# A change to a kernel

A Trainium2 kernel in Tile for eight cores. Each change is traced through the code before it is run; then its result is given, and at the end why.

## The inputs

From the reference program:

~~~python
kernel_name = 'mk_decoder_postln_d1_seqx_r8_ddc8bf'
~~~

The reference program's inputs, by name, type and shape, before any split over the cores:

~~~text
x: bfloat16 [4, 512, 128]
ctx_1024: bfloat16 [4, 77, 128]
L0_attn_W_qkv: bfloat16 [384, 128]
L0_attn_W_o: bfloat16 [128, 128]
L0_xattn_Wq: bfloat16 [128, 128]
L0_xattn_bq: bfloat16 [128]
L0_xattn_Wk: bfloat16 [128, 128]
L0_xattn_bk: bfloat16 [128]
L0_xattn_Wv: bfloat16 [128, 128]
L0_xattn_bv: bfloat16 [128]
L0_xattn_Wo: bfloat16 [128, 128]
L0_xattn_bo: bfloat16 [128]
L0_ffn_Wg: bfloat16 [128, 8]
L0_ffn_W1: bfloat16 [8, 128, 512]
L0_ffn_b1: bfloat16 [8, 512]
L0_ffn_W2: bfloat16 [8, 512, 128]
L0_ffn_b2: bfloat16 [8, 128]
~~~

## The kernel

This version passes the check below. Lines that stand in the diff are not repeated here, as marked.

~~~python
import contextlib
import numpy as np
import concourse.bass as bass
from concourse import mybir
BF = mybir.dt.bfloat16
F32 = mybir.dt.float32
I32 = mybir.dt.int32
ACTF = mybir.ActivationFunctionType
# ... lines 9 to 14 stand in the diff
EPS = 1e-5
BLKS = ((0, 3), (1, 2))
GROUP = [list(range(8))]
def input_shard_spec():
    return {
        "x": (("core_a", "core_b"), None, None),
        "ctx_1024": (("core_a", "core_b"), None, None),
    }
def _tables():
    import ml_dtypes
    slopes = np.array([(2.0 ** -0.5) ** (i + 1) for i in range(H)])
    pos = np.arange(128)
    tab = np.zeros((128, 3 * 128 + 4 * 32))
    tab[:, 0:128] = np.eye(128)
    tab[:, 128:256] = np.eye(128) - 1.0 / 128
    tab[:, 256:384] = pos[:, None] <= pos[None, :]
    for kb in range(4):
        blk = np.ones((128, H, 2))
        blk[:, :, 0] = np.exp(-slopes[None, :] * (kb * 128 + pos)[:, None])
        tab[:, 384 + kb * 32:416 + kb * 32] = blk.reshape(128, 32)
    tabf = np.zeros((128, 128 + 8))
    tabf[:, 0:128] = np.eye(128)
    for j in range(4):
        tabf[:, 128 + j] = ((pos % 32) // 8 == j) * HD ** -0.5
    for row in range(16):
        r, j = row // 2, row % 2
        tabf[row, 132] = 4 * (r // 2) + BLKS[r % 2][j]
    return np.ascontiguousarray(tab).astype(ml_dtypes.bfloat16), tabf.astype(np.float32)
def kernel(tc, ins, outs):
    nc = tc.nc
    out = outs[0]
    tab_np, tabf_np = _tables()
    tab_d = nc.inline_tensor(tab_np, name="tab")
    tabf_d = nc.inline_tensor(tabf_np, name="tabf")
    with contextlib.ExitStack() as es:
        cst = es.enter_context(tc.tile_pool(name="cst", bufs=1))
        wk = es.enter_context(tc.tile_pool(name="wk", bufs=2))
# ... lines 52 to 84 stand in the diff
        bvb = cst.tile([SK, D], BF, name="bvb")
        nc.sync.dma_start(out=bvb[:], in_=ins["L0_xattn_bv"][:].unsqueeze(0).to_broadcast([SK, D]))
# ... lines 87 to 92 stand in the diff
        nc.sync.dma_start(out=wg[:], in_=ins["L0_ffn_Wg"][:, :])
        for q in range(2):
            nc.sync.dma_start(
# ... lines 96 to 102 stand in the diff
        t_i = cst.tile([128, 1], I32, name="t_i")
        nc.vector.tensor_scalar(out=t_i[:], in0=pid_i[:], scalar1=1, scalar2=None, op0=ALU.bitwise_and)
# ... lines 105 to 115 stand in the diff
        nc.gpsimd.memset(ones[:], 1.0)
        onesd = cst.tile([128, 128], BF, name="onesd")
        nc.gpsimd.memset(onesd[:], 1.0 / 128)
        nonesd = cst.tile([128, 128], BF, name="nonesd")
        nc.gpsimd.memset(nonesd[:], -1.0 / 128)
        mhalf = cst.tile([128, 2], F32, name="mhalf")
# ... lines 122 to 142 stand in the diff
        for i, (ct_, add) in enumerate(((-1.0, 0.0), (-3.0, 3.0))):
            a = cst.tile([16, 1], F32, name=f"ordA{i}")
            nc.gpsimd.tensor_scalar(out=a[:], in0=tc_[0:16, :], scalar1=ct_, scalar2=add, op0=ALU.mult, op1=ALU.add)
            b = cst.tile([16, 1], F32, name=f"ordB{i}")
# ... lines 147 to 251 stand in the diff
            nc.vector.tensor_tensor(
# ... lines 253 to 270 stand in the diff
            nc.vector.tensor_scalar(
                out=junk[:], in0=sl, scalar1=1e-13, scalar2=0.0, op0=ALU.is_ge, op1=ALU.add, accum_out=good[:, i, n:n + 1]
            )
            nc.vector.tensor_scalar(
# ... lines 275 to 404 stand in the diff
        ez = cst.tile([128, 2, 8], F32, name="ez")
        nc.vector.scalar_tensor_tensor(out=ez[:], in0=th[:], scalar=1.0, in1=thn[:], op0=ALU.add, op1=ALU.mult)
        z = cst.tile([128, 2, 1], F32, name="z")
        nc.vector.reduce_sum(out=z[:], in_=ez[:], axis=AX.X)
        s2 = cst.tile([128, 2, 1], F32, name="s2")
        nc.vector.tensor_tensor(out=s2[:], in0=ez[:, :, 0:1], in1=ez[:, :, 1:2], op=ALU.add)
        den = cst.tile([128, 2, 1], F32, name="den")
        nc.vector.scalar_tensor_tensor(out=den[:], in0=z[:], scalar=1e-9, in1=s2[:], op0=ALU.mult, op1=ALU.add)
        nc.vector.reciprocal(out=den[:], in_=den[:])
        wts = cst.tile([128, 2, 2], F32, name="wts")
        nc.vector.tensor_tensor(out=wts[:], in0=ez[:, :, 0:2], in1=den[:].to_broadcast([128, 2, 2]), op=ALU.mult)
        wo = cst.tile([128, 2, 2, 8], F32, name="wo")
        nc.vector.tensor_tensor(
# ... lines 418 to 424 stand in the diff
            mm(cp[:, i, 0:16], pre[:, i, :], call[:, 0:16], start=False)
        mm(cp[:, 2, 0:17], ones[0:16, :], call[:], start=False)
        tot1 = cst.tile([128, 1, E], F32, name="tot1")
        nc.vector.tensor_scalar(out=tot1[:], in0=cp[:, 2:3, 0:8], scalar1=CAP, scalar2=None, op0=ALU.min)
        p2 = cst.tile([128, 2, 2, 8], F32, name="p2")
        nc.vector.tensor_copy(out=p2[:, :, 0, :], in_=cp[:, 0:2, 0:8])
        nc.vector.tensor_tensor(
            out=p2[:, :, 1, :], in0=cp[:, 0:2, 8:16], in1=tot1[:].to_broadcast([128, 2, 8]), op=ALU.add
        )
        kw = cst.tile([128, 2, 2, 8], F32, name="kw")
        nc.vector.scalar_tensor_tensor(out=kw[:], in0=p2[:], scalar=CAP, in1=wo[:], op0=ALU.is_le, op1=ALU.mult)
# ... lines 436 to 496 stand in the diff
~~~

## The check

Each version is built for the chip and then run in the instruction-level simulator with its race detector on. The run must end, and the outputs must be finite and agree with the reference within bounds. A version can fail by a data race, a semaphore race, a deadlock, NaN or inf, wrong values, a read of memory that it has not written, or a refusal by the build. The simulator fills memory that was never written with NaN and refuses most reads of bytes that still belong to an earlier tile. Tile gives a tile its slot at its first write; tiles of one tag take their slots in the order in which the code first writes them, while other ready work may be reordered; a deadlock over slots is found when the kernel is built. The race detector takes semaphore waits and drains, with what follows from them, as order. Queue order serves between TensorE's matmuls and transposes, except in the row-tile case below; on another engine it does not order a compute instruction's write after an earlier compute instruction's read, whatever the distance. It also counts as data races, when nothing orders them, two engines on one PSUM bank and 32-partition quadrant, reads included; two matmuls from different row tiles of one tiling mode into one bank and quadrant; and two Pool instructions in which different Q7 cores both read or both write the same 16 partitions, the cores being counted from each operand's start partition. A wait on an engine's compute instruction covers its earlier compute instructions. Most reads of SBUF or PSUM bytes last written under another tensor's name are refused, padding included.

## Change 1, to the kernel above

~~~diff
--- before.py
+++ after.py
@@ -9,6 +9,7 @@
 ALU = mybir.AluOpType
 AX = mybir.AxisListType
 PSUM = bass.MemoryType.PSUM
+ET = mybir.EngineType
 H, HD, D, E, HID = 16, 8, 128, 8, 512
 SK = 77
 CAP = 256.0
@@ -52,33 +53,34 @@
         pp = es.enter_context(tc.tile_pool(name="pp", bufs=4))
         ps_sc = es.enter_context(tc.tile_pool(name="ps_sc", bufs=2, space=PSUM))
         ps_b = es.enter_context(tc.tile_pool(name="ps_b", bufs=1, space=PSUM))
-        ps_f = es.enter_context(tc.tile_pool(name="ps_f", bufs=2, space=PSUM))
-        def fbank(shape, dt=F32, name="f"):
-            return ps_f.tile(shape, dt, name=name, tag="f")
+        ps_f = es.enter_context(tc.tile_pool(name="ps_f", bufs=1, space=PSUM))
+        def fbank(tag, shape, dt=F32, name="f"):
+            return ps_f.tile(shape, dt, name=name, tag=tag)
         def mm(o, lhsT, rhs, start=True, stop=True):
             nc.tensor.matmul(o, lhsT=lhsT, rhs=rhs, start=start, stop=stop, skip_group_check=True)
+        es.enter_context(tc.manual_schedule(engines={ET.PE, ET.Activation, ET.DVE, ET.SP}))
+        nc.scalar.preload_act_table_set("natural_log_exp_and_others")
+        ident_t = cst.tile([128, 128], BF, name="ident")
+        ident = ident_t[:]
+        nc.gpsimd.memset(ident, 1.0)
+        nc.gpsimd.affine_select(
+            out=ident, in_=ident, pattern=[[1, 128]], compare_op=ALU.is_equal, fill=0.0, base=0, channel_multiplier=-1
+        )
         pid_i = cst.tile([128, 1], I32, name="pid_i")
-        pidt = nc.partition_id_tensor
-        nc.sync.dma_start(out=pid_i[:], in_=pidt[:, :].bitcast(I32).to_broadcast([128, 1]))
-        tab = cst.tile([128, 512], BF, name="tab")
-        nc.scalar.dma_start(out=tab[:], in_=tab_d[:, :])
+        nc.sync.dma_start(out=pid_i[:], in_=nc.partition_id_tensor[:, :].bitcast(I32).to_broadcast([128, 1]))
         xs = cst.tile([128, 4, D], BF, name="xs")
         nc.sync.dma_start(out=xs[:], in_=ins["x"][:, :, :].rearrange("b (s p) d -> p (b s) d", p=128))
         wqkv = cst.tile([128, 3, D], BF, name="wqkv")
-        nc.scalar.dma_start(out=wqkv[:], in_=ins["L0_attn_W_qkv"][:, :].rearrange("(s p) d -> p s d", p=128))
+        nc.scalar.dma_start(out=wqkv[:], in_=ins["L0_attn_W_qkv"][:, :].rearrange("(p s) d -> p s d", s=3))
         tabf = cst.tile([128, 136], F32, name="tabf")
-        nc.sync.dma_start(out=tabf[:], in_=tabf_d[:, :])
+        nc.scalar.dma_start(out=tabf[:], in_=tabf_d[:, :])
+        tab = cst.tile([128, 512], BF, name="tab")
+        nc.sync.dma_start(out=tab[:], in_=tab_d[:, :])
         wx = cst.tile([128, 5, D], BF, name="wx")
         for i, n in enumerate(("L0_attn_W_o", "L0_xattn_Wo", "L0_xattn_Wk", "L0_xattn_Wv", "L0_xattn_Wq")):
             nc.gpsimd.dma_start(out=wx[:, i, :], in_=ins[n][:, :])
         cx = cst.tile([SK, D], BF, name="cx")
         nc.sync.dma_start(out=cx[:], in_=ins["ctx_1024"][:, :, :].rearrange("b s d -> (b s) d"))
-        w1 = cst.tile([128, E, HID], BF, name="w1")
-        w2 = cst.tile([128, E, 4, D], BF, name="w2")
-        for q in range(2):
-            nc.sync.dma_start(
-                out=w1[:, 4 * q:4 * q + 4, :], in_=ins["L0_ffn_W1"][4 * q:4 * q + 4, :, :].rearrange("e d h -> d e h")
-            )
         bcol = cst.tile([128, 3], BF, name="bcol")
         for i, n in enumerate(("L0_xattn_bq", "L0_xattn_bk", "L0_xattn_bo")):
             nc.sync.dma_start(out=bcol[:, i:i + 1], in_=ins[n][:].unsqueeze(1))
@@ -87,6 +89,12 @@
         b1t = cst.tile([128, HID], BF, name="b1t")
         nc.gpsimd.memset(b1t[:], 0.0)
         nc.sync.dma_start(out=b1t[0:E, :], in_=ins["L0_ffn_b1"][:, :])
+        w1 = cst.tile([128, E, HID], BF, name="w1")
+        w2 = cst.tile([128, E, 4, D], BF, name="w2")
+        for q in range(2):
+            nc.sync.dma_start(
+                out=w1[:, 4 * q:4 * q + 4, :], in_=ins["L0_ffn_W1"][4 * q:4 * q + 4, :, :].rearrange("e d h -> d e h")
+            )
         b2t = cst.tile([E, D], BF, name="b2t")
         nc.sync.dma_start(out=b2t[:], in_=ins["L0_ffn_b2"][:, :])
         wg = cst.tile([128, E], BF, name="wg")
@@ -96,7 +104,7 @@
                 out=w2[:, 4 * q:4 * q + 4, :, :],
                 in_=ins["L0_ffn_W2"][4 * q:4 * q + 4, :, :].rearrange("e (p c) d -> p e c d", p=128),
             )
-        ident, cmat, tri = tab[:, 0:128], tab[:, 128:256], tab[:, 256:384]
+        cmat, tri = tab[:, 128:256], tab[:, 256:384]
         walibi = tab[:, 384:512].rearrange("p (k h c) -> p k h c", k=4, c=2)
         identf = tabf[:, 0:128]
         hmask = [tabf[:, 128 + j:129 + j] for j in range(4)]
@@ -105,11 +113,11 @@
         tc_ = cst.tile([128, 1], F32, name="tcol")
         nc.vector.tensor_copy(out=tc_[:], in_=t_i[:])
         ncol = cst.tile([128, 1], F32, name="ncol")
-        nc.vector.tensor_scalar(out=ncol[:], in0=tc_[:], scalar1=-1.0, scalar2=1.0, op0=ALU.mult, op1=ALU.add)
+        nc.vector.tensor_scalar(out=ncol[:], in0=t_i[:], scalar1=-1.0, scalar2=1.0, op0=ALU.mult, op1=ALU.add)
+        idN = cst.tile([128, 128], BF, name="idN")
+        nc.vector.tensor_scalar(out=idN[:], in0=ident, scalar1=ncol[:], scalar2=None, op0=ALU.mult)
         idT = cst.tile([128, 128], BF, name="idT")
         nc.vector.tensor_scalar(out=idT[:], in0=ident, scalar1=tc_[:], scalar2=None, op0=ALU.mult)
-        idN = cst.tile([128, 128], BF, name="idN")
-        nc.vector.tensor_scalar(out=idN[:], in0=ident, scalar1=ncol[:], scalar2=None, op0=ALU.mult)
         zeros = cst.tile([128, 128], BF, name="zeros")
         nc.gpsimd.memset(zeros[:], 0.0)
         ones = cst.tile([128, 128], BF, name="ones")
@@ -122,21 +130,31 @@
         nc.gpsimd.memset(mhalf[:], -0.5)
         epsc = cst.tile([128, 1], F32, name="epsc")
         nc.gpsimd.memset(epsc[:], EPS)
-        warm = cst.tile([128, 1], F32, name="warm")
-        nc.scalar.activation(out=warm[:], in_=epsc[:], func=ACTF.Ln)
-        nc.scalar.activation(out=warm[:], in_=epsc[:], func=ACTF.Exp)
+        def pmul(o, src, col):
+            nc.gpsimd.tensor_scalar(out=o, in0=src, scalar1=col, scalar2=0.0, op0=ALU.mult, op1=ALU.add)
         masks = cst.tile([128, 2, 128], BF, name="masks")
-        nc.gpsimd.tensor_scalar(out=masks[:, 0, :], in0=tri, scalar1=tc_[:], scalar2=None, op0=ALU.max)
-        nc.gpsimd.tensor_scalar(out=masks[:, 1, :], in0=tri, scalar1=ncol[:], scalar2=None, op0=ALU.max)
+        antit = cst.tile([128, 128], BF, name="antit")
+        nc.gpsimd.tensor_scalar(out=antit[:], in0=tri, scalar1=-1.0, scalar2=1.0, op0=ALU.mult, op1=ALU.add)
+        pmul(masks[:, 0, :], antit[:], tc_[:])
+        nc.gpsimd.tensor_tensor(out=masks[:, 0, :], in0=masks[:, 0, :], in1=tri, op=ALU.add)
         wt = cst.tile([128, 5, H, 2], BF, name="wt")
         nc.gpsimd.tensor_copy(out=wt[:, 0:2], in_=walibi[:, 0:2])
-        nc.gpsimd.tensor_scalar(out=wt[:, 2], in0=walibi[:, 1], scalar1=tc_[:], scalar2=None, op0=ALU.mult)
-        nc.gpsimd.tensor_scalar(out=wt[:, 3], in0=walibi[:, 2], scalar1=ncol[:], scalar2=None, op0=ALU.mult)
+        va = cst.tile([128, 5, H, HD + 2], BF, name="va")
+        nc.gpsimd.tensor_copy(out=va[:, 0, :, HD:HD + 2], in_=wt[:, 0])
+        pmul(wt[:, 2], walibi[:, 1], tc_[:])
+        pmul(wt[:, 3], walibi[:, 2], ncol[:])
+        pmul(masks[:, 1, :], antit[:], ncol[:])
+        nc.gpsimd.tensor_tensor(out=masks[:, 1, :], in0=masks[:, 1, :], in1=tri, op=ALU.add)
         wa = cst.tile([128, H, 2], BF, name="wa")
-        nc.gpsimd.tensor_scalar(out=wa[:], in0=walibi[:, 2], scalar1=tc_[:], scalar2=None, op0=ALU.mult)
+        pmul(wa[:], walibi[:, 2], tc_[:])
         wb = cst.tile([128, H, 2], BF, name="wb")
-        nc.gpsimd.tensor_scalar(out=wb[:], in0=walibi[:, 3], scalar1=ncol[:], scalar2=None, op0=ALU.mult)
+        pmul(wb[:], walibi[:, 3], ncol[:])
         nc.gpsimd.tensor_tensor(out=wt[:, 4], in0=wa[:], in1=wb[:], op=ALU.add)
+        nc.gpsimd.tensor_copy(out=va[:, 1:5, :, HD:HD + 2], in_=wt[:, 1:5])
+        bcf = cst.tile([128, 3], F32, name="bcf")
+        nc.gpsimd.tensor_copy(out=bcf[:, 0:2], in_=bcol[:, 0:2])
+        vx = cst.tile([SK, H, HD + 1], BF, name="vx")
+        nc.gpsimd.memset(vx[:, :, HD:HD + 1], 1.0)
         pidf = cst.tile([16, 1], F32, name="pidf")
         nc.gpsimd.tensor_copy(out=pidf[:], in_=pid_i[0:16, :])
         pre = cst.tile([16, 2, 128], BF, name="pre")
@@ -147,105 +165,86 @@
             nc.gpsimd.tensor_scalar(out=b[:], in0=pidf[:], scalar1=2.0, scalar2=a[:], op0=ALU.mult, op1=ALU.add)
             m1 = cst.tile([16, 1], F32, name=f"ordM{i}")
             nc.gpsimd.tensor_scalar(out=m1[:], in0=tabf[0:16, 132:133], scalar1=b[:], scalar2=None, op0=ALU.is_lt)
-            nc.gpsimd.tensor_scalar(out=pre[:, i, :], in0=ones[0:16, :], scalar1=m1[:], scalar2=None, op0=ALU.mult)
+            pmul(pre[:, i, :], ones[0:16, :], m1[:])
+        wgf = cst.tile([128, E], F32, name="wgf")
+        nc.gpsimd.tensor_copy(out=wgf[:], in_=wg[:])
+        sel = cst.tile([128, 2, 2], BF, name="sel")
+        nc.gpsimd.memset(sel[:], 0.0)
+        nc.gpsimd.memset(sel[:, 0, 0:1], 1.0)
+        nc.gpsimd.memset(sel[:, 1, 1:2], 1.0)
+        nc.gpsimd.tensor_scalar(
+            out=b1t[0:E, :], in0=b1t[0:E, :], scalar1=1.0 / 128, scalar2=0.0, op0=ALU.mult, op1=ALU.add
+        )
         xT = cst.tile([128, 6, 128], BF, name="xT")
         wT = cst.tile([128, 3, 128], BF, name="wT")
-        tpw = fbank([128, 3, 128], name="tpw")
-        for i in range(3):
-            mm(tpw[:, i, :], wqkv[:, i, :], ident, start=(i == 0))
-        nc.scalar.copy(out=wT[:], in_=tpw[:])
         xa = ps_sc.tile([128, 2, 512], F32, name="xa", tag="sc")
         SEL = (
             (0, 0, ((0, ident),)),
-            (0, 1, ((2, idN), (1, idT))),
-            (1, 0, ((0, idN), (1, idT))),
-            (1, 1, ((3, idN), (1, idT))),
+            (1, 0, ((0, idN[:]), (1, idT[:]))),
+            (0, 1, ((2, idN[:]), (1, idT[:]))),
+            (1, 1, ((3, idN[:]), (1, idT[:]))),
             (1, 2, ((1, ident),)),
-            (1, 3, ((3, idN), (2, idT))),
+            (1, 3, ((3, idN[:]), (2, idT[:]))),
         )
-        for bank, col, terms in SEL:
+        for bank_, col, terms in SEL[0:4]:
             for n, (s, idm) in enumerate(terms):
-                mm(xa[:, bank, col * 128:(col + 1) * 128], xs[:, s, :], idm[:] if idm is not ident else ident,
-                   start=(col == 0 and n == 0), stop=True)
+                mm(xa[:, bank_, col * 128:(col + 1) * 128], xs[:, s, :], idm, start=(col == 0 and n == 0))
         nc.vector.tensor_copy(out=xT[:, 0:2, :].rearrange("p s q -> p (s q)"), in_=xa[:, 0, 0:256])
         nc.scalar.copy(out=xT[:, 2:4, :].rearrange("p s q -> p (s q)"), in_=xa[:, 1, 0:256])
-        nc.vector.tensor_copy(out=xT[:, 4:6, :].rearrange("p s q -> p (s q)"), in_=xa[:, 1, 256:512])
-        qk = ps_sc.tile([128, 2, 512], F32, name="qk", tag="sc")
+        tpw = fbank("fA", [128, 3, 128], name="tpw")
+        tpv = tpw[:].rearrange("d s q -> d (s q)").rearrange("d (p s) -> d s p", s=3)
+        for i in range(3):
+            mm(tpv[:, i, :], wqkv[:, i, :], ident, start=(i == 0))
+        nc.vector.tensor_copy(out=wT[:, 0:2, :], in_=tpw[:, 0:2, :])
+        xb = ps_b.tile([128, 512], F32, name="xb", tag="bk0")
+        for col, (s, idm) in ((0, (1, ident)), (1, (3, idN[:])), (1, (2, idT[:]))):
+            mm(xb[:, col * 128:(col + 1) * 128], xs[:, s, :], idm, start=(col == 0))
         qbd = cst.tile([128, 3, 4, 128], BF, name="qbd")
         kT = cst.tile([128, 4, 128], BF, name="kT")
-        mm(qk[:, 0, 0:256], wT[:, 0, :], xT[:, 2:4, :])
-        mm(qk[:, 1, 0:256], wT[:, 1, :], xT[:, 0:2, :])
-        def qmask(eng, lo, n, j, src):
-            o = qbd[:, lo:lo + n, j, :]
+        qk = ps_sc.tile([128, 2, 512], F32, name="qk", tag="sc")
+        kb_ = ps_b.tile([128, 512], F32, name="kb", tag="bk1")
+        mm(kb_[:, 0:256], wT[:, 1, :], xT[:, 0:2, :])
+        for n in range(2):
+            mm(qk[:, n, 0:256], wT[:, 0, :], xT[:, 2:4, :])
+        def qmask(eng, slot, j):
+            o, src = qbd[:, slot, j, :], qk[:, eng, slot * 128:(slot + 1) * 128]
             if eng == 0:
                 nc.scalar.activation(out=o, in_=src, func=ACTF.Copy, scale=hmask[j])
             else:
                 nc.vector.tensor_scalar(out=o, in0=src, scalar1=hmask[j], scalar2=None, op0=ALU.mult)
-        qsrc = qk[:, 0, 0:256].rearrange("p (s q) -> p s q", s=2)
-        qmask(0, 0, 2, 0, qsrc)
-        nc.vector.tensor_copy(out=kT[:, 0:2, :].rearrange("p s q -> p (s q)"), in_=qk[:, 1, 0:256])
-        qmask(1, 0, 2, 1, qsrc)
-        qmask(0, 0, 2, 2, qsrc)
-        qmask(1, 0, 2, 3, qsrc)
-        mm(qk[:, 0, 256:384], wT[:, 0, :], xT[:, 5, :], start=False)
-        mm(qk[:, 1, 256:512], wT[:, 1, :], xT[:, 4:6, :], start=False)
-        vp = fbank([128, 4, H, HD], name="vp")
-        for n, s in enumerate((0, 1, 4, 5)):
-            mm(vp[:, n], xT[:, s, :], wT[:, 2, :], start=(n == 0))
-        va = cst.tile([128, 5, H, HD + 2], BF, name="va")
-        nc.gpsimd.tensor_copy(out=va[:, :, :, HD:HD + 2], in_=wt[:])
+        nc.vector.tensor_copy(out=kT[:, 0:2, :].rearrange("p s q -> p (s q)"), in_=kb_[:, 0:256])
+        for j in range(2):
+            qmask(0, 0, j)
+            qmask(1, 0, 2 + j)
+        nc.scalar.copy(out=wT[:, 2, :], in_=tpw[:, 2, :])
+        for j in range(2):
+            qmask(0, 1, j)
+            qmask(1, 1, 2 + j)
         def scale_v(s5, s):
             nc.vector.tensor_tensor(
                 out=va[:, s5, :, 0:HD], in0=vp[:, s], in1=wt[:, s5, :, 0:1].to_broadcast([128, H, HD]), op=ALU.mult
             )
-        scale_v(0, 0)
-        scale_v(2, 1)
-        qsrc = qk[:, 0, 256:384].unsqueeze(1)
-        for j in range(4):
-            qmask(1, 2, 1, j, qsrc)
-        nc.vector.tensor_copy(out=kT[:, 2:4, :].rearrange("p s q -> p (s q)"), in_=qk[:, 1, 256:512])
-        scale_v(3, 1)
-        scale_v(4, 3)
-        scale_v(1, 2)
-        wxT = cst.tile([128, 5, 128], BF, name="wxT")
-        tx = fbank([128, 4, 128], name="tx")
-        for i in range(4):
-            mm(tx[:, i, :], wx[:, i, :], cmat if i < 2 else ident, start=(i == 0))
-        nc.vector.tensor_copy(out=wxT[:, 0:4, :], in_=tx[:])
-        woT, woxT, wkxT, wvxT, wqxT = (wxT[:, i, :] for i in range(5))
-        tx2 = fbank([128, 512], name="tx2")
-        mm(tx2[:, 0:128], wx[:, 4, :], ident)
-        mm(tx2[:, 128:128 + SK], cx[:], ident[0:SK, 0:SK], start=False)
-        bcf = cst.tile([128, 3], F32, name="bcf")
-        mm(tx2[:, 256:257], cmat, bcol[:, 2:3], start=False)
-        nc.vector.tensor_copy(out=wqxT, in_=tx2[:, 0:128])
-        cT = cst.tile([128, SK], BF, name="cT")
-        nc.vector.tensor_copy(out=cT[:], in_=tx2[:, 128:128 + SK])
-        nc.vector.tensor_copy(out=bcf[:, 2:3], in_=tx2[:, 256:257])
-        nc.gpsimd.tensor_copy(out=bcf[:, 0:2], in_=bcol[:, 0:2])
-        kv = fbank([128, 512], name="kv")
-        mm(kv[:, 0:SK], wkxT, cT[:])
-        mm(kv[0:SK, 128:256], cT[:], wvxT, start=False)
-        kx0 = cst.tile([128, SK], BF, name="kx0")
-        nc.vector.tensor_scalar(out=kx0[:], in0=kv[:, 0:SK], scalar1=bcf[:, 1:2], scalar2=None, op0=ALU.add)
-        kbd = cst.tile([128, 4, SK], BF, name="kbd")
-        for j in range(4):
-            nc.gpsimd.tensor_scalar(out=kbd[:, j, :], in0=kx0[:], scalar1=hmask[j], scalar2=None, op0=ALU.mult)
-        vx = cst.tile([SK, H, HD + 1], BF, name="vx")
-        nc.gpsimd.memset(vx[:, :, HD:HD + 1], 1.0)
-        nc.vector.tensor_tensor(
-            out=vx[:, :, 0:HD], in0=kv[0:SK, 128:256].rearrange("p (h d) -> p h d", h=H),
-            in1=bvb[:].rearrange("p (h d) -> p h d", h=H), op=ALU.add,
-        )
+        def late_setup():
+            nc.vector.tensor_copy(out=xT[:, 4:6, :].rearrange("p s q -> p (s q)"), in_=xb[:, 0:256])
+            for n in range(2):
+                mm(qk[:, n, 256:384], wT[:, 0, :], xT[:, 5, :], start=False)
+            nc.vector.tensor_copy(out=wT[:, 2, :], in_=tpw[:, 2, :])
+            mm(kb_[:, 256:512], wT[:, 1, :], xT[:, 4:6, :], start=False)
+            for n, s in enumerate((0, 1, 4, 5)):
+                mm(vp[:, n], xT[:, s, :], wT[:, 2, :], start=(n == 0))
+        vp = fbank("fB", [128, 4, H, HD], name="vp")
         def bank(i, width):
             t = ps_b.tile([128, 512], F32, name=f"bk{i}", tag=f"bk{i}")
-            return t[:, 0:H * width].rearrange("p (h c) -> p h c", h=H), t[:, 160:288], t[:, 288:416]
+            return t[:, 0:H * width].rearrange("p (h c) -> p h c", h=H), t[:, 160:288], t[:, 288:416], t[:, 416:424]
         good = cst.tile([128, 2, 4], F32, name="good")
         x1r = [cst.tile([128, 128], F32, name=f"x1r{i}") for i in range(2)]
-        x2f = [cst.tile([128, 128], F32, name=f"x2f{i}") for i in range(2)]
         u = cst.tile([128, 2, 128], BF, name="u")
         acc = [cst.tile([128, D], F32, name=f"acc{i}") for i in range(2)]
-        def project(pvt, ca, cb, wo, resid):
+        qx = [cst.tile([128, 128], BF, name=f"qx{i}") for i in range(2)]
+        lg = cst.tile([128, 2, E], F32, name="lg")
+        banks = [None, None]
+        def heads_out(i):
+            pvt, ca, cb, _ = banks[i]
             rl = wk.tile([128, H, 1], F32, name="rl")
             nc.vector.reciprocal(out=rl[:], in_=pvt[:, :, HD:HD + 1])
             at = wk.tile([128, H, HD], BF, name="at")
@@ -253,18 +252,6 @@
                 out=at[:], in0=pvt[:, :, 0:HD], in1=rl[:].to_broadcast([128, H, HD]), op=ALU.mult
             )
             mm(cb, at[:].rearrange("p h d -> p (h d)"), ident)
-            aT = wk.tile([128, 128], BF, name="aT")
-            nc.vector.tensor_copy(out=aT[:], in_=cb)
-            mm(ca, resid[0], resid[1], stop=False)
-            mm(ca, wo, aT[:], start=False)
-        def rstd(ca, cb):
-            sq = wk.tile([128, 128], BF, name="sq")
-            nc.scalar.activation(out=sq[:], in_=ca, func=ACTF.Square)
-            mm(cb, onesd[:], sq[:])
-            r = wk.tile([128, 128], F32, name="r")
-            nc.scalar.activation(out=r[:], in_=cb, func=ACTF.Ln, bias=epsc[:])
-            nc.scalar.activation(out=r[:], in_=r[:], func=ACTF.Exp, scale=-0.5)
-            return r
         def guard(pvt, lo, hi, i, n):
             sl = pvt[:, :, lo:hi]
             junk = wk.tile([128, H, hi - lo], BF, name="junk")
@@ -275,130 +262,292 @@
                 out=junk[:], in0=sl, scalar1=1e13, scalar2=0.0, op0=ALU.is_le, op1=ALU.add,
                 accum_out=good[:, i, n + 1:n + 2],
             )
-        banks = [bank(i, HD + 2) for i in range(2)]
-        for i in range(2):
-            mm(banks[i][0], zeros[:], va[:, 0], stop=False)
-        def self_slot(ks, qs, mk, vs):
-            for gp in range(2):
-                sc = ps_sc.tile([128, 2, 512], F32, name="sc", tag="sc")
-                for gi in range(2):
-                    g = gp * 2 + gi
-                    r = slice(32 * g, 32 * g + 32)
+        def chain1(i):
+            pvt, ca, cb, _ = banks[i]
+            heads_out(i)
+            mm(ca, cmat, xT[:, 2 if i == 0 else 5, :], stop=False)
+            yield
+            aT = wk.tile([128, 128], BF, name="aT")
+            nc.vector.tensor_copy(out=aT[:], in_=cb)
+            mm(ca, woT, aT[:], start=False)
+            yield
+            sq = wk.tile([128, 128], BF, name="sq")
+            nc.scalar.activation(out=sq[:], in_=ca, func=ACTF.Square)
+            mm(cb, onesd[:], sq[:])
+            caf = wk.tile([128, 128], BF, name="caf")
+            nc.vector.tensor_copy(out=caf[:], in_=ca)
+            yield
+            r = wk.tile([128, 128], F32, name="r")
+            nc.scalar.activation(out=r[:], in_=cb, func=ACTF.Ln, bias=epsc[:])
+            mm(cb, wqxT, caf[:])
+            nc.scalar.activation(out=r[:], in_=r[:], func=ACTF.Exp, scale=-0.5)
+            yield
+            q = wk.tile([128, 128], F32, name="q")
+            nc.vector.tensor_tensor(out=q[:], in0=cb, in1=r[:], op=ALU.mult)
+            nc.vector.tensor_scalar(out=qx[i][:], in0=q[:], scalar1=bcf[:, 0:1], scalar2=None, op0=ALU.add)
+            yield
+            nc.vector.tensor_tensor(out=x1r[i][:], in0=ca, in1=r[:], op=ALU.mult)
+            nc.gpsimd.tensor_scalar(
+                out=x1r[i][:], in0=x1r[i][:], scalar1=1.0, scalar2=bcf[:, 2:3], op0=ALU.mult, op1=ALU.add
+            )
+            guard(pvt, HD, HD + 2, i, 0)
+        def chain2(i):
+            pvt, ca, cb, lgp = banks[i]
+            heads_out(i)
+            mm(ca, x1r[i][:], identf, stop=False)
+            yield
+            aT = wk.tile([128, 128], BF, name="aT")
+            nc.vector.tensor_copy(out=aT[:], in_=cb)
+            mm(ca, aT[:], woxT, start=False)
+            yield
+            st = wk.tile([128, 6], F32, name="st2")
+            nc.vector.bn_stats(out=st[:], in_=ca)
+            mv = wk.tile([128, 2], F32, name="mv2")
+            nc.vector.bn_aggr(out=mv[:], in_=st[:])
+            rs = wk.tile([128, 1], F32, name="rs")
+            nc.gpsimd.tensor_scalar(out=rs[:], in0=mv[:, 1:2], scalar1=EPS, scalar2=-0.5, op0=ALU.add, op1=ALU.pow)
+            nc.vector.tensor_scalar(out=acc[i][:], in0=ca, scalar1=rs[:], scalar2=None, op0=ALU.mult)
+            yield
+            nc.tensor.transpose(cb, acc[i][:], identf)
+            yield
+            nc.vector.tensor_scalar(out=u[:, i, :], in0=cb, scalar1=1.0, scalar2=None, op0=ALU.add)
+            x2t = wk.tile([128, 128], F32, name="x2t")
+            nc.vector.tensor_copy(out=x2t[:], in_=cb)
+            yield
+            mm(lgp, x2t[:], wgf[:])
+            nc.vector.tensor_copy(out=lg[:, i, :], in_=lgp)
+            guard(pvt, HD, HD + 1, i, 2)
+        SLOT = {
+            "A": (0, 0, masks[:, 0, :], ((0, 0),)),
+            "B": (1, 1, masks[:, 1, :], ((2, 0), (3, 1))),
+            "C": (0, 2, None, ((0, 1),)),
+            "D": (2, 2, None, ((1, 1),)),
+            "E": (3, 2, tri, ((4, 1),)),
+        }
+        sc_t, pr_t = {}, {}
+        def S(key):
+            s, gp = key
+            sc = ps_sc.tile([128, 2, 512], F32, name="sc", tag="sc")
+            sc_t[key] = sc
+            for gi in range(2):
+                g = gp * 2 + gi
+                r = slice(32 * g, 32 * g + 32)
+                if s in SLOT:
+                    ks, qs, _, _ = SLOT[s]
                     mm(sc[:, gi, :], kT[r, ks, :], qbd[r, qs, :, :].rearrange("p j q -> p (j q)"))
-                pr = pp.tile([128, 2, 4, 128], BF, name="pr", tag="pr")
-                nc.scalar.activation(out=pr[:].rearrange("p a j q -> p a (j q)"), in_=sc[:], func=ACTF.Exp)
-                if mk is not None:
-                    flat = pr[:].rearrange("p a j q -> p (a j) q")
-                    nc.vector.tensor_tensor(
-                        out=flat, in0=flat, in1=mk.unsqueeze(1).to_broadcast([128, 8, 128]), op=ALU.mult
-                    )
-                for gi in range(2):
+                else:
                     for j in range(4):
-                        h = (gp * 2 + gi) * 4 + j
-                        for vslot, blk in vs:
+                        mm(sc[0:SK, gi, j * 128:(j + 1) * 128], kbd[r, j, :], qx[s][r, :], start=(j == 0))
+        def X(key):
+            s, gp = key
+            pr = pp.tile([128, 2, 4, 128], BF, name="pr", tag="pr")
+            pr_t[key] = pr
+            n = 128 if s in SLOT else SK
+            nc.scalar.activation(
+                out=pr[0:n].rearrange("p a j q -> p a (j q)"), in_=sc_t.pop(key)[0:n], func=ACTF.Exp
+            )
+        def M(key):
+            mk = SLOT[key[0]][2]
+            if mk is not None:
+                flat = pr_t[key][:].rearrange("p a j q -> p (a j) q")
+                nc.vector.tensor_tensor(
+                    out=flat, in0=flat, in1=mk.unsqueeze(1).to_broadcast([128, 8, 128]), op=ALU.mult
+                )
+        def P(key):
+            s, gp = key
+            pr = pr_t.pop(key)
+            for gi in range(2):
+                for j in range(4):
+                    h = (gp * 2 + gi) * 4 + j
+                    if s in SLOT:
+                        for vslot, blk in SLOT[s][3]:
                             mm(banks[blk][0][:, h, :], pr[:, gi, j, :], va[:, vslot, h, :], start=False, stop=False)
-        def chain1(i):
-            pvt, ca, cb = banks[i]
-            project(pvt, ca, cb, woT, (cmat, xT[:, 2 if i == 0 else 5, :]))
-            r = rstd(ca, cb)
-            x1b = wk.tile([128, 128], BF, name="x1b")
-            nc.vector.tensor_tensor(out=x1b[:], in0=ca, in1=r[:], op=ALU.mult)
-            mm(cb, wqxT, x1b[:])
-            qx = wk.tile([128, 128], BF, name="qx")
-            nc.vector.tensor_scalar(out=qx[:], in0=cb, scalar1=bcf[:, 0:1], scalar2=None, op0=ALU.add)
-            nc.vector.tensor_tensor(out=x1r[i][:], in0=ca, in1=r[:], op=ALU.mult)
-            nc.gpsimd.tensor_scalar(out=x1r[i][:], in0=x1r[i][:], scalar1=bcf[:, 2:3], scalar2=None, op0=ALU.add)
-            guard(pvt, HD, HD + 2, i, 0)
-            return qx
-        def cross(i, qx):
-            banks[i] = bank(i, HD + 1)
-            pvt = banks[i][0]
-            mm(pvt, zeros[0:SK, :], vx[:], stop=False)
-            for gp in range(2):
-                sc = ps_sc.tile([128, 2, 512], F32, name="sc", tag="sc")
-                for gi in range(2):
-                    g = gp * 2 + gi
-                    r = slice(32 * g, 32 * g + 32)
-                    for j in range(4):
-                        mm(sc[0:SK, gi, j * 128:(j + 1) * 128], kbd[r, j, :], qx[r, :], start=(j == 0))
-                pr = pp.tile([128, 2, 4, 128], BF, name="pr", tag="pr")
-                nc.scalar.activation(
-                    out=pr[0:SK].rearrange("p a j q -> p a (j q)"), in_=sc[0:SK], func=ACTF.Exp
-                )
-                for gi in range(2):
-                    for j in range(4):
-                        h = (gp * 2 + gi) * 4 + j
-                        mm(pvt[:, h, :], pr[0:SK, gi, j, :], vx[:, h, :], start=False, stop=False)
-        lg_p = fbank([128, 2, E], name="lgp")
-        wgf = cst.tile([128, E], F32, name="wgf")
-        nc.gpsimd.tensor_copy(out=wgf[:], in_=wg[:])
-        def chain2(i):
-            pvt, ca, cb = banks[i]
-            project(pvt, ca, cb, woxT, (identf, x1r[i][:]))
-            r = rstd(ca, cb)
-            nc.vector.tensor_tensor(out=x2f[i][:], in0=ca, in1=r[:], op=ALU.mult)
-            nc.vector.tensor_scalar(out=u[:, i, :], in0=x2f[i][:], scalar1=1.0, scalar2=None, op0=ALU.add)
-            mm(lg_p[:, i, :], x2f[i][:], wgf[:], start=(i == 0))
-            nc.tensor.transpose(cb, x2f[i][:], identf)
-            nc.vector.tensor_copy(out=acc[i][:], in_=cb)
-            guard(pvt, HD, HD + 1, i, 2)
+                    else:
+                        mm(banks[s][0][:, h, :], pr[0:SK, gi, j, :], vx[:, h, :], start=False, stop=False)
         w1f = cst.tile([128, E, 4, 128], BF, name="w1f")
-        nc.gpsimd.tensor_scalar(out=b1t[0:E, :], in0=b1t[0:E, :], scalar1=1.0 / 128, scalar2=None, op0=ALU.mult)
         def fold(e):
-            v = fbank([128, HID], name="v")
+            v = fbank("fA" if e % 2 == 0 else "fB", [128, HID], name="v")
             mm(v[:], nonesd[:], w1[:, e, :], stop=False)
             mm(v[:], ident[:, e:e + 1].to_broadcast([128, 128]), b1t[:], start=False)
             nc.vector.tensor_tensor(
                 out=w1f[:, e].rearrange("d c p -> d p c"), in0=v[:].rearrange("d (p c) -> d p c", c=4),
                 in1=w1[:, e, :].rearrange("d (p c) -> d p c", c=4), op=ALU.add,
             )
-        self_slot(0, 0, masks[:, 0, :], ((0, 0),))
-        self_slot(1, 1, masks[:, 1, :], ((2, 0), (3, 1)))
-        self_slot(3, 2, tri, ((4, 1),))
-        qx_lo = chain1(0)
-        self_slot(0, 2, None, ((0, 1),))
-        self_slot(2, 2, None, ((1, 1),))
-        cross(0, qx_lo)
-        qx_hi = chain1(1)
-        cross(1, qx_hi)
-        chain2(0)
-        chain2(1)
-        for e in range(E):
-            fold(e)
-        gwarm = wk.tile([128, 1], F32, name="gwarm")
-        nc.scalar.activation(out=gwarm[:], in_=x2f[1][:, 0:1], func=ACTF.Gelu_apprx_tanh)
+        wxT = cst.tile([128, 5, 128], BF, name="wxT")
+        woT, woxT, wkxT, wvxT, wqxT = (wxT[:, i, :] for i in range(5))
+        cT = cst.tile([128, SK], BF, name="cT")
+        kx0 = cst.tile([128, SK], BF, name="kx0")
+        kbd = cst.tile([128, 4, SK], BF, name="kbd")
+        xt = {}
+        def cross_setup(step):
+            if step == 0:
+                tx = fbank("fA", [128, 4, 128], name="tx")
+                for i in range(4):
+                    mm(tx[:, i, :], wx[:, i, :], cmat if i < 2 else ident, start=(i == 0))
+                nc.vector.tensor_copy(out=wxT[:, 0:4, :], in_=tx[:])
+            elif step == 1:
+                tx2 = fbank("fB", [128, 512], name="tx2")
+                mm(tx2[:, 0:SK], cx[:], ident[0:SK, 0:SK])
+                mm(tx2[:, 128:256], wx[:, 4, :], ident, start=False)
+                mm(tx2[:, 256:257], cmat, bcol[:, 2:3], start=False)
+                nc.vector.tensor_copy(out=cT[:], in_=tx2[:, 0:SK])
+                nc.vector.tensor_copy(out=wqxT, in_=tx2[:, 128:256])
+                nc.vector.tensor_copy(out=bcf[:, 2:3], in_=tx2[:, 256:257])
+            elif step == 2:
+                kv = fbank("fA", [128, 512], name="kv")
+                mm(kv[:, 0:SK], wkxT, cT[:])
+                mm(kv[0:SK, 128:256], cT[:], wvxT, start=False)
+                nc.vector.tensor_scalar(out=kx0[:], in0=kv[:, 0:SK], scalar1=bcf[:, 1:2], scalar2=None, op0=ALU.add)
+                for j in range(4):
+                    pmul(kbd[:, j, :], kx0[:], hmask[j])
+                nc.vector.tensor_tensor(
+                    out=vx[:, :, 0:HD], in0=kv[0:SK, 128:256].rearrange("p (h d) -> p h d", h=H),
+                    in1=bvb[:].rearrange("p (h d) -> p h d", h=H), op=ALU.add,
+                )
+        SELF = [(s, gp) for s in "ABCED" for gp in range(2)]
+        SEQ = SELF + [(0, 0), (0, 1)]
+        S(SEQ[0])
+        S(SEQ[1])
+        late_setup()
+        scale_v(0, 0)
+        c_lo = c_hi = None
+        for n, key in enumerate(SELF):
+            X(key)
+            if n == 0:
+                banks[0] = bank(0, HD + 2)
+                mm(banks[0][0], zeros[:], va[:, 0], stop=False)
+            S(SEQ[n + 2])
+            if n in (5, 6, 7, 8, 9):
+                next(c_lo, None)
+            M(key)
+            if n == 0:
+                scale_v(2, 1)
+                scale_v(3, 1)
+                for j in range(4):
+                    qmask(1, 2, j)
+                nc.vector.tensor_copy(out=kT[:, 2:4, :].rearrange("p s q -> p (s q)"), in_=kb_[:, 256:512])
+                banks[1] = bank(1, HD + 2)
+                mm(banks[1][0], zeros[:], va[:, 0], stop=False)
+            if n == 1:
+                scale_v(4, 3)
+                scale_v(1, 2)
+                cross_setup(0)
+            if n in (2, 3):
+                cross_setup(n - 1)
+            P(key)
+            if n == 3:
+                c_lo = chain1(0)
+                next(c_lo)
+            if n in (4, 6, 7, 8):
+                fold((4, 6, 7, 8).index(n))
+        for _ in c_lo:
+            pass
+        banks[0] = bank(0, HD + 1)
+        mm(banks[0][0], zeros[0:SK, :], vx[:], stop=False)
+        c_hi = chain1(1)
+        next(c_hi)
+        X((0, 0))
+        next(c_hi)
+        P((0, 0))
+        fold(4)
+        next(c_hi)
+        X((0, 1))
+        next(c_hi)
+        P((0, 1))
+        next(c_hi)
+        S((1, 0))
+        S((1, 1))
+        for _ in c_hi:
+            pass
+        banks[1] = bank(1, HD + 1)
+        mm(banks[1][0], zeros[0:SK, :], vx[:], stop=False)
+        c_lo = chain2(0)
+        next(c_lo)
+        X((1, 0))
+        next(c_lo)
+        fold(5)
+        P((1, 0))
+        X((1, 1))
+        next(c_lo)
+        fold(6)
+        next(c_lo)
+        P((1, 1))
+        nc.scalar.preload_act_table_set("gelu_apprx_tanh_and_others")
+        next(c_lo)
+        c_hi = chain2(1)
+        next(c_hi)
+        hT_t = {}
+        def L1(i, p):
+            hp = ps_sc.tile([128, 2, 4, 128], F32, name="hp", tag="sc")
+            for n in range(2):
+                for c in range(4):
+                    mm(hp[:, n, c, :], w1f[:, 2 * p + n, c, :], u[:, i, :], start=(c == 0))
+            hT = pp.tile([128, 2, 4, 128], BF, name="hT", tag="hT")
+            nc.scalar.activation(out=hT[:], in_=hp[:], func=ACTF.Gelu_apprx_tanh)
+            hT_t[i, p] = hT
+        ys = {}
+        def L2(i, p):
+            hT = hT_t.pop((i, p))
+            y = ys[i, p // 2]
+            for n in range(2):
+                col = (2 * p + n) % 4
+                for c in range(4):
+                    mm(y[:, col, :], hT[:, n, c, :], w2[:, 2 * p + n, c, :], start=(col == 0 and c == 0))
+        def mix(i, p):
+            for n in range(2):
+                e = 2 * p + n
+                nc.vector.scalar_tensor_tensor(
+                    out=acc[i][:], in0=ys[i, p // 2][:, e % 4, :], scalar=comb[:, i, e:e + 1], in1=acc[i][:],
+                    op0=ALU.mult, op1=ALU.add,
+                )
+        L1(0, 0)
+        next(c_hi)
+        fold(7)
+        for _ in c_lo:
+            pass
+        ys[0, 0] = ps_b.tile([128, 4, D], F32, name="ylo", tag="bk0")
+        next(c_hi)
+        L1(0, 1)
+        next(c_hi)
+        L2(0, 0)
+        next(c_hi)
+        next(c_hi, None)
+        L1(0, 2)
+        for _ in c_hi:
+            pass
         mx = cst.tile([128, 2, 8], F32, name="mx")
         for i in range(2):
-            nc.vector.max(out=mx[:, i, :], in_=lg_p[:, i, :])
+            nc.vector.max(out=mx[:, i, :], in_=lg[:, i, :])
         oh = cst.tile([128, 2, 17], BF, name="oh")
         nc.vector.tensor_tensor(
             out=oh[:, :, 0:16].rearrange("p i (k e) -> p i k e", k=2),
-            in0=lg_p[:].unsqueeze(2).to_broadcast([128, 2, 2, 8]),
+            in0=lg[:].unsqueeze(2).to_broadcast([128, 2, 2, 8]),
             in1=mx[:, :, 0:2].unsqueeze(3).to_broadcast([128, 2, 2, 8]), op=ALU.is_equal,
         )
         gs = cst.tile([128, 2, 2], F32, name="gs")
-        nc.gpsimd.tensor_tensor(out=gs[:], in0=good[:, :, 0:2], in1=good[:, :, 2:4], op=ALU.add)
-        gt = cst.tile([128, 2, 1], F32, name="gt")
-        nc.gpsimd.tensor_tensor(out=gt[:], in0=gs[:, :, 0:1], in1=gs[:, :, 1:2], op=ALU.add)
-        nc.gpsimd.tensor_scalar(out=oh[:, :, 16:17], in0=gt[:], scalar1=95.5, scalar2=None, op0=ALU.is_lt)
-        sel = cst.tile([128, 2, 2], BF, name="sel")
-        nc.gpsimd.memset(sel[:], 0.0)
-        nc.gpsimd.memset(sel[:, 0, 0:1], 1.0)
-        nc.gpsimd.memset(sel[:, 1, 1:2], 1.0)
-        ct_p = fbank([2, 17], name="ctp")
+        nc.vector.tensor_tensor(out=gs[:], in0=good[:, :, 0:2], in1=good[:, :, 2:4], op=ALU.add)
+        nc.vector.tensor_tensor(out=gs[:, :, 0:1], in0=gs[:, :, 0:1], in1=gs[:, :, 1:2], op=ALU.add)
+        nc.vector.tensor_scalar(out=oh[:, :, 16:17], in0=gs[:, :, 0:1], scalar1=95.5, scalar2=None, op0=ALU.is_lt)
+        rt = fbank("fB", [128, 512], name="rt")
+        ct_p, cp, cbp = rt[0:2, 16:33], rt[:, 64:160].rearrange("p (i k) -> p i k", i=3), rt[0:E, 160:416]
+        yb = rt[:, 160:416].rearrange("p (i d) -> p i d", i=2)
         for i in range(2):
-            mm(ct_p[:], sel[:, i, :], oh[:, i, :], start=(i == 0), stop=(i == 1))
+            mm(ct_p, sel[:, i, :], oh[:, i, :], start=(i == 0), stop=(i == 1))
         ct = cst.tile([2, 17], BF, name="ct")
-        nc.vector.tensor_copy(out=ct[:], in_=ct_p[:])
+        nc.vector.tensor_copy(out=ct[:], in_=ct_p)
         call = cst.tile([16, 17], BF, name="call")
         with tc.collective(replica_groups=GROUP, shared_outs=[call[:]], sems=1) as cc:
             (recv,) = cc.sems
             inc = cc.remote_dma_broadcast_einops(call[:], ct[:], remote_sem=recv, repeat="R p f -> S (R p) f")
             cc.wait_inc(recv, inc, acquire=[call[:]])
         dm = cst.tile([128, 2, 8], F32, name="dm")
-        nc.gpsimd.tensor_tensor(out=dm[:], in0=mx[:], in1=mx[:, :, 0:1].to_broadcast([128, 2, 8]), op=ALU.subtract)
+        nc.vector.tensor_tensor(out=dm[:], in0=mx[:], in1=mx[:, :, 0:1].to_broadcast([128, 2, 8]), op=ALU.subtract)
         th = cst.tile([128, 2, 8], F32, name="th")
         nc.scalar.activation(out=th[:], in_=dm[:], func=ACTF.Tanh, scale=0.5)
+        L2(0, 1)
+        ys[0, 1] = fbank("fA", [128, 4, D], name="ylo2")
+        L1(0, 3)
+        L2(0, 2)
         thn = cst.tile([128, 2, 8], F32, name="thn")
         nc.vector.tensor_scalar(out=thn[:], in0=th[:], scalar1=-1.0, scalar2=1.0, op0=ALU.mult, op1=ALU.add)
         nc.vector.reciprocal(out=thn[:], in_=thn[:])
@@ -418,7 +567,11 @@
             out=wo[:], in0=oh[:, :, 0:16].rearrange("p i (k e) -> p i k e", k=2),
             in1=wts[:].unsqueeze(3).to_broadcast([128, 2, 2, 8]), op=ALU.mult,
         )
-        cp = fbank([128, 3, 32], name="cp")
+        L1(1, 0)
+        L2(0, 3)
+        ys[1, 0] = ps_b.tile([128, 4, D], F32, name="yhi", tag="bk1")
+        L1(1, 1)
+        L2(1, 0)
         for i in range(2):
             mm(cp[:, i, 0:16], tri, oh[:, i, 0:16], start=(i == 0), stop=False)
         for i in range(2):
@@ -436,61 +589,51 @@
         comb = cst.tile([128, 2, E], F32, name="comb")
         nc.vector.tensor_tensor(out=comb[:], in0=kw[:, :, 0, :], in1=kw[:, :, 1, :], op=ALU.add)
         combb = cst.tile([128, 2, E], BF, name="combb")
-        nc.gpsimd.tensor_copy(out=combb[:], in_=comb[:])
-        cb_p = fbank([E, 2, 128], name="cbp")
+        nc.vector.tensor_copy(out=combb[:], in_=comb[:])
         for i in range(2):
-            mm(cb_p[:, i, :], combb[:, i, :], ident, start=(i == 0))
+            mm(cbp[:, 128 * i:128 * i + 128], combb[:, i, :], ident, start=(i == 0))
         cbT = cst.tile([E, 2, 128], BF, name="cbT")
-        nc.vector.tensor_copy(out=cbT[:], in_=cb_p[:])
-        yb = fbank([128, 2, D], name="yb")
+        nc.vector.tensor_copy(out=cbT[:].rearrange("p i d -> p (i d)"), in_=cbp)
+        L1(1, 2)
+        L2(1, 1)
         for i in range(2):
             mm(yb[:, i, :], cbT[:, i, :], b2t[:], start=(i == 0))
         for i in range(2):
             nc.vector.tensor_tensor(out=acc[i][:], in0=yb[:, i, :], in1=acc[i][:], op=ALU.add)
-        for e in range(E):
-            hp = ps_sc.tile([128, 4, 256], F32, name="hp", tag="sc")
-            for c in range(4):
-                mm(hp[:, c, :], w1f[:, e, c, :], u[:], start=(c % 2 == 0))
-            hT = pp.tile([128, 4, 256], BF, name="hT", tag="hT")
-            nc.scalar.activation(out=hT[:], in_=hp[:], func=ACTF.Gelu_apprx_tanh)
-            if e % 2:
-                b = (e // 2) % 2
-                yp = ps_b.tile([128, 2, D], F32, name="yp", tag=f"bk{b}")
-            else:
-                yp = fbank([128, 2, D], name="yp")
-            for i in range(2):
-                for c in range(4):
-                    mm(yp[:, i, :], hT[:, c, i * 128:(i + 1) * 128], w2[:, e, c, :], start=(i == 0 and c == 0))
-            for i in range(2):
-                nc.vector.scalar_tensor_tensor(
-                    out=acc[i][:], in0=yp[:, i, :], scalar=comb[:, i, e:e + 1], in1=acc[i][:], op0=ALU.mult, op1=ALU.add
-                )
-        mv = cst.tile([128, 2, 2], F32, name="mv")
-        for i in range(2):
-            st = wk.tile([128, 6], F32, name="st")
-            nc.vector.bn_stats(out=st[:], in_=acc[i][:])
-            nc.vector.bn_aggr(out=mv[:, i, :], in_=st[:])
-        ve = cst.tile([128, 2], F32, name="ve")
-        nc.vector.tensor_scalar(out=ve[:], in0=mv[:, :, 1], scalar1=EPS, scalar2=None, op0=ALU.add)
-        rs = cst.tile([128, 2], F32, name="rs")
-        nc.gpsimd.tensor_tensor(out=rs[:], in0=ve[:], in1=mhalf[:], op=ALU.pow)
+        for p in range(4):
+            mix(0, p)
+        L1(1, 3)
+        ys[1, 1] = fbank("fB", [128, 4, D], name="yhi2")
+        L2(1, 2)
         every = cst.tile([128, 8, 2 * D], BF, name="every")
         ov = out.rearrange("b (k t w) d -> t b k (w d)", t=64, w=2)
         mine = cst.tile([128, 2, D], BF, name="mine")
-        for i in range(2):
+        def finish_norm(i):
+            st = wk.tile([128, 6], F32, name="st")
+            nc.vector.bn_stats(out=st[:], in_=acc[i][:])
+            mv = wk.tile([128, 2], F32, name="mv")
+            nc.vector.bn_aggr(out=mv[:], in_=st[:])
+            rs = wk.tile([128, 1], F32, name="rsf")
+            nc.gpsimd.tensor_scalar(out=rs[:], in0=mv[:, 1:2], scalar1=EPS, scalar2=-0.5, op0=ALU.add, op1=ALU.pow)
             nc.vector.tensor_scalar(
-                out=mine[:, i, :], in0=acc[i][:], scalar1=mv[:, i, 0:1], scalar2=rs[:, i:i + 1],
-                op0=ALU.subtract, op1=ALU.mult,
-            )
-        with tc.collective(replica_groups=GROUP, shared_outs=[every[:]], sems=2) as cc:
-            for i in range(2):
-                dst = every[64 * i:64 * i + 64]
+                out=mine[:, i, :], in0=acc[i][:], scalar1=mv[:, 0:1], scalar2=rs[:], op0=ALU.subtract, op1=ALU.mult
+            )
+        def send(i):
+            dst = every[64 * i:64 * i + 64]
+            with tc.collective(replica_groups=GROUP, shared_outs=[dst], sems=1) as cc:
                 inc = cc.remote_dma_broadcast_einops(
-                    dst, mine[:, i, :], remote_sem=cc.sems[i], repeat="R (t w) d -> S t R (w d)", sizes={"w": 2}
+                    dst, mine[:, i, :], remote_sem=cc.sems[0], repeat="R (t w) d -> S t R (w d)", sizes={"w": 2}
                 )
-            for i in range(2):
-                cc.wait_inc(cc.sems[i], inc, acquire=[every[64 * i:64 * i + 64]])
-        for i in range(2):
-            ev = every[64 * i:64 * i + 64].rearrange("t (b u) f -> t b u f", u=2)
+                cc.wait_inc(cc.sems[0], inc, acquire=[dst])
+            ev = dst.rearrange("t (b u) f -> t b u f", u=2)
             for t in range(2):
                 (nc.sync if t == 0 else nc.scalar).dma_start(out=ov[:, :, BLKS[t][i], :], in_=ev[:, :, t, :])
+        finish_norm(0)
+        mix(1, 0)
+        mix(1, 1)
+        L2(1, 3)
+        mix(1, 2)
+        mix(1, 3)
+        finish_norm(1)
+        send(0)
+        send(1)
~~~

### Trace

1. The hunks, in order.
- ET is added. `ps_f` goes from two bufs under tag "f" to one buf each under "fA" and "fB". `manual_schedule` covers PE, Activation, DVE and SP. `ident` is now built on Pool. `wqkv` gets a new row layout, and DMAs move between queues.
- `w1`/`w2` loads move later. `cmat` and `tri` still come from `tab`; `ncol` reads `t_i`.
- `pmul`, `antit`, `masks`, `va`, `bcf`, `vx`, `wgf`, `sel` and the `b1t` scaling move to an early Pool section.
- `xa`, `tpw`, `xb`, `qk`, `kb_` (tags sc, fA, bk0, sc, bk1) carry the projections. `late_setup` holds their second half.
- `project`, `rstd`, `self_slot` and `cross` become the generators `chain1`, `chain2` and the stages S, X, M, P.
- A hand-written pipeline issues stages, `fold`s and `next(...)` calls; L1, L2 and mix interleave with routing.
- `rt` packs four routing results into one fB bank. The final exchange becomes one collective per half.

2. PSUM space. A `ps_sc` tile [128, 2, 512] F32 is 4096 B, two banks; two bufs make four. bk0 and bk1 add two, fA and fB two more: eight banks, exactly the total.

3. Does the new `wqkv` layout still give the same `wT`? `wqkv[p, s]` holds W row 3p+s. `tpv` views column 3p+s of `tpw` as [d, s, p], so matmul i writes W[3p+i, d] to column 3p+i. `tpw[:, 0, :]` is then rows 0 to 127 transposed, as needed. `start=(i == 0)` clears the bank's bits once, and the later strided writes meet clear bits and overwrite, as the Trainium skill's PSUM page describes. Values hold.

4. `masks`: antit is 1 - tri, times t, plus tri. For 0/1 inputs this equals max(tri, t). `pmul` adds 0.0 only. `ident`: memset to 1.0, then `affine_select` keeps column minus partition equal to 0. The same Pool partitions are written and read. Both close.

5. Slots of tag "sc". First writes: `xa`, `qk`, then S(("A",0)) and S(("A",1)). `xa` is finished after the two xT copies, so A0 takes its place. `qk` is still needed by `late_setup` and by `qmask(1, 2, j)`, both after S(("A",1)). Does A1 wait on `qk` in a cycle on PE? A slot is given from the free pool at first write. A0's slot is freed by X(("A",0)) on Activation, which needs only A0's matmuls and earlier Activation work (qmasks, a copy). A1 can take that slot, and `late_setup` follows. S(("B",0)) then takes whichever is freed next, A1's by X(("A",1)) or `qk`'s by DVE's qmasks. Neither needs B0, so no cycle is forced under per-engine order.

6. bk and f tags. `xb` (bk0) is last read by `late_setup`'s copy before `banks[0]` is written; `kb_` (bk1) is last read by the kT copy before `banks[1]`. `tpw` (fA) is last read in `late_setup`, before `tx` at n=1; `vp` (fB) is last read by scale_v(1, 2) at n=1, before `tx2` at n=2. These are in order.

7. The chain-to-pipeline alignment. `chain1` has five yields. Segment 1: `heads_out` and `mm(ca, cmat, ...)`. Segment 2: aT and `mm(ca, woT, ...)`. Segment 3: sq, the variance matmul, caf. Segment 4: Ln, `mm(cb, wqxT, caf[:])`, Exp. Segment 5: q and `nc.vector.tensor_scalar(out=qx[i][:], ...)`. Segment 6: x1r and guard.

8. The loop drives them. At n=3, after P, `c_lo = chain1(0)` and `next(c_lo)` run segment 1. Then `if n in (5, 6, 7, 8, 9): next(c_lo, None)`: n=5 runs segment 2, n=6 segment 3, n=7 segment 4, n=8 segment 5, n=9 segment 6. Block 0 takes P from A (n=0, 1) and B (n=2, 3) only, so starting at n=3 is right.

9. Who reads `qx[0]`, and when? SELF has ten keys, A0 to D1 in the order ABCED, and `SEQ = SELF + [(0, 0), (0, 1)]`, so SEQ[10] is (0, 0). `S(SEQ[n + 2])` reaches it at n=8. For that key S issues `mm(sc[0:SK, gi, ...], kbd[r, j, :], qx[s][r, :], start=(j == 0))` with s=0, reading all four partition groups of `qx[0]` through gp.

10. Within trip n=8 the order is `X(key)`, `S(SEQ[n + 2])`, then `next(c_lo, None)`. S thus comes before segment 5, the only writer of `qx[0]`. Is there an earlier write? `qx = [cst.tile([128, 128], BF, name=f"qx{i}") for i in range(2)]` only names the tile, with no memset, and the one assignment is in `chain1`. The matmul is traced when `qx[0]` has no writer, so Tile records no read-after-write edge to segment 5; the later write is instead ordered after the read. gp=0 reads partitions 0 to 63 of unwritten bytes. S((0,1)) at n=9 comes after segment 5 and reads correct data.

11. Could a reorder save it? No: dependencies come from trace order, PE is under manual order, and the write would wait on the read.

12. The high half as a comparison: five `next(c_hi)` calls run segments 1 to 5 before `S((1, 0))`, so that read is written first. `kbd` and `vx` are complete at n=3, before any cross stage. Only the low half is one trip short.

13. Remaining places. In chain2, `mm(lgp, ...)` starts a fresh group in the bank after ca and cb are finished, and clears bits only. In `rt`, `cp` starts after `ct_p` is copied out, and `cbp` and `yb` overlap only after the cbT copy. `ys[0, 1]` takes fA after the last even fold, fold(6), and `ys[1, 1]` takes fB after `rt`'s last read in acc. No earlier fault appears.

14. Ranking. The read of `qx[0]` at n=8 is certain on every schedule. The slot question in step 5 is a lesser doubt. By its nature this read is a read of never-written memory. The forecast is that failure.

Verdict before the run: it reads memory that it has not written, or goes out of bounds (chance of passing: 4 in 100).

### Result

The version was refused by the build.

~~~text
AssertionError: tensor_scalar on nc.gpsimd: op0=add and op1=pow must each be one of bypass, add, subtract, mult, max, min, is_equal, is_gt, is_ge, is_le, is_lt, the Pool engine's TENSOR_SCALAR op set (neuron-cc: NCC_IXCG966 "Instruction engine check failed (Pool)"; a bit-vector op pair is a Vector-engine-only form there, NCC_IBIR766). not_equal and the bit-vector ops run on nc.vector.tensor_scalar; divide, pow, mod and abs_max on neither engine's tensor_scalar
~~~

## Trying a fix

The build refuses `op0=add and op1=pow` in a `nc.gpsimd.tensor_scalar`. The change wrote that pair in `chain2`, on tile "rs", and again in `finish_norm`, on tile "rsf". The code that `finish_norm` replaced added EPS with a `tensor_scalar`, then used a Pool `tensor_tensor` with `mhalf`; the message rules pow out of both engines' `tensor_scalar`. The repair splits both calls into an add and that `tensor_tensor` pow, with one column of `mhalf`, which still holds -0.5. Moving the call to DVE would not do. Separately, steps 9 and 10 hold: at n=8 `S(SEQ[10])` reads `qx[0]` before segment 5 writes it. The tuple (4, 5, 6, 7, 8) runs segment 5 at n=7; all its inputs exist after n=3.

~~~diff
--- before.py
+++ after.py
@@ -306,5 +306,6 @@
             nc.vector.bn_aggr(out=mv[:], in_=st[:])
             rs = wk.tile([128, 1], F32, name="rs")
-            nc.gpsimd.tensor_scalar(out=rs[:], in0=mv[:, 1:2], scalar1=EPS, scalar2=-0.5, op0=ALU.add, op1=ALU.pow)
+            nc.gpsimd.tensor_scalar(out=rs[:], in0=mv[:, 1:2], scalar1=EPS, scalar2=0.0, op0=ALU.add, op1=ALU.add)
+            nc.gpsimd.tensor_tensor(out=rs[:], in0=rs[:], in1=mhalf[:, 0:1], op=ALU.pow)
             nc.vector.tensor_scalar(out=acc[i][:], in0=ca, scalar1=rs[:], scalar2=None, op0=ALU.mult)
             yield
@@ -418,5 +419,5 @@
                 mm(banks[0][0], zeros[:], va[:, 0], stop=False)
             S(SEQ[n + 2])
-            if n in (5, 6, 7, 8, 9):
+            if n in (4, 5, 6, 7, 8):
                 next(c_lo, None)
             M(key)
@@ -615,5 +616,6 @@
             nc.vector.bn_aggr(out=mv[:], in_=st[:])
             rs = wk.tile([128, 1], F32, name="rsf")
-            nc.gpsimd.tensor_scalar(out=rs[:], in0=mv[:, 1:2], scalar1=EPS, scalar2=-0.5, op0=ALU.add, op1=ALU.pow)
+            nc.gpsimd.tensor_scalar(out=rs[:], in0=mv[:, 1:2], scalar1=EPS, scalar2=0.0, op0=ALU.add, op1=ALU.add)
+            nc.gpsimd.tensor_tensor(out=rs[:], in0=rs[:], in1=mhalf[:, 0:1], op=ALU.pow)
             nc.vector.tensor_scalar(
                 out=mine[:, i, :], in0=acc[i][:], scalar1=mv[:, 0:1], scalar2=rs[:], op0=ALU.subtract, op1=ALU.mult
~~~

Both pow calls return to a form that the earlier kernel built, and every Pool operand starts at partition 0. No tile is added. With the shifted tuple `qx[0]` is written at n=7 and read at n=8, while bank 0 receives its last P at n=3. The remaining risk is a fault that the early refusal hid: the slots of tag "sc" under manual order, the act table preload, or `shared_outs` on half of `every`. These leave a moderate doubt. Chance of passing: 72 in 100.

The patched version passed the check.

The pass confirms that the split add and power build, and that the patched version runs with values in bounds. The patch cures the fault for the check and adds no needless order; it gives up the fused instruction in both functions. The tuple edit was not tested alone, and nothing ran on a chip. "all its inputs exist after n=3" is false: segment 5 also reads `cb` and `r[:]`, which segment 4 produces at n=6.

## Why change 1 failed

The rule is the builder's: both ops of a Pool `tensor_scalar` come from a listed set, whatever another instruction of that engine takes. Before the change the power stood in a Pool `tensor_tensor`, outside that rule. The second fault has its own rule: a tile must be written, in code order, before the line that reads it, since dependencies come from that order.

On a chip. The build refuses this version, so no program exists and nothing reaches a chip.

The trace in hindsight. Step 13 went wrong. It cleared `chain2` by looking only at PSUM groups, ended with "No earlier fault appears", and never opened the `rs` line there; no step visited `finish_norm`. The diff showed a reason to doubt the new form: the removed lines took the power with `nc.gpsimd.tensor_tensor(out=rs[:], in0=ve[:], in1=mhalf[:], op=ALU.pow)`, and the fused form stands nowhere in the printed old code.

Steps 8 to 10 found the second fault. No run shows its outcome, and the patched version does not have it. Step 9 slipped in saying that this key reads all four partition groups; with gp=0 it reads two, partitions 0 to 63, as step 10 has it. Step 1 slipped in saying that the `w2` loads move: the diff moves the two `tile` lines and the `w1` loads only. Step 14 ranked the `qx[0]` read first, yet the assertion on an op comes while the kernel is being built, before any simulation.

To carry over. When a change writes a new `tensor_scalar` on `nc.gpsimd`, fused from two instructions or not, check both `op0` and `op1` against the set that the engine takes there; `pow` accepted in a Pool `tensor_tensor` does not make it legal in `tensor_scalar`.
